# A change to a kernel

A Trainium2 kernel in raw Bass. Each change is traced through the code before it is run; then its result is given, and at the end why.

## The inputs

From the reference program:

~~~python
kernel_name = 'mk_vit_tower_d1_tok_img256_r4_248e32'
~~~

The reference program's inputs, by name, type and shape:

~~~text
x: float32 [32, 64, 64, 64]
L0_tok_ln_q_w: float32 [64]
L0_tok_ln_q_b: float32 [64]
L0_tok_Wq: float32 [64, 64]
L0_tok_ln_kv_w: float32 [64]
L0_tok_ln_kv_b: float32 [64]
L0_tok_Wkv: float32 [128, 64]
L0_tok_proj_w: float32 [64, 64]
L0_tok_proj_b: float32 [64]
L0_attn_Wx: float32 [64, 128]
L0_attn_bx: float32 [128]
L0_attn_Wbc: float32 [64, 256]
L0_attn_bbc: float32 [256]
L0_attn_Wd: float32 [64, 128]
L0_attn_bd: float32 [128]
L0_attn_Wy: float32 [128, 64]
L0_attn_by: float32 [64]
L0_ffn_w1s: float32 [255, 64]
L0_ffn_b1s: float32 [255]
L0_ffn_w2s: float32 [255, 64, 64]
L0_ffn_b2s: float32 [255, 64]
~~~

## The kernel

This version passes the check below. Parts that the changes do not touch are left out, as marked.

~~~python
import numpy as np
import concourse.bass as bass
from concourse import mybir
from contextlib import ExitStack
F32 = mybir.dt.float32
F32R = mybir.dt.float32r
ALU = mybir.AluOpType
ACT = mybir.ActivationFunctionType
AX = mybir.AxisListType
P = 128
B, C, HW = 32, 64, 64
S = 4
TH = HW // S
TOK = TH * TH
NP = S * S
HEADS = 8
HD = C // HEADS
PIX = HW * HW
# ... lines 19 to 25 stand in the diff
        return ctx.enter_context(nc.sbuf_tensor(name, shape, dt))
    def bank(name):
        return ctx.enter_context(nc.psum_tensor(name, [P, CH], F32))
# ... lines 29 to 74 stand in the diff
            ("w_zeroed", "w_loaded", "w_masks", "w_scaled", "w_prod", "w_folded"))
        with nc.Block() as block:
            @block.sync
# ... lines 78 to 88 stand in the diff
            def _(pool):
                g = nc.gpsimd
                n = [0]
                def step(ins):
                    ins.then_inc(masks, 1)
                    n[0] += 1
                    pool.wait_ge(masks, n[0])
                def band(view, fill_outside, lo_base, lo_pat, lo_mul, hi_base, hi_pat, hi_mul):
                    step(g.affine_select(out=view, in_=view, compare_op=ALU.is_ge, fill=fill_outside, base=lo_base,
                                         pattern=lo_pat, channel_multiplier=lo_mul))
                    step(g.affine_select(out=view, in_=view, compare_op=ALU.is_ge, fill=fill_outside, base=hi_base,
                                         pattern=hi_pat, channel_multiplier=hi_mul))
                step(g.memset(avg[:, :], 1.0 / C))
                for m in range(2):
                    v = avg[:, C * m:C * m + C]
                    band(v, 0.0, -C * m, [[0, C]], 1, C * m + C - 1, [[0, C]], -1)
# ... lines 105 to 107 left out
                step(g.tensor_tensor(cen[:, :], cen[:, :], avg[:, :], ALU.subtract))
# ... lines 109 to 112 left out
                    band(v, 0.0, 0, [[-HD, 16]], 1, HD - 1, [[HD, 16]], -1)
                step(g.memset(msel[:, :, :], 0.0))
                for e in range(2):
                    for b in range(2):
                        v = msel[:, e, 16 * e + 8 * b:16 * e + 8 * b + 8]
                        step(g.memset(v, 1.0 / C))
                        band(v, 0.0, -C * b, [[0, 8]], 1, C * b + C - 1, [[0, 8]], -1)
                step(g.memset(e_f[:, :, :], 1.0))
                band(e_f[:, :, :], 0.0, 0, [[16 * HD, NCH], [1, P]], -HD, HD - 1, [[-16 * HD, NCH], [-1, P]], HD)
                step(g.memset(eps[:, :], EPS))
# ... lines 123 to 146 stand in the diff
                pe.wait_ge(masks, CENTRED)
                for i in range(3):
# ... lines 149 to 564 stand in the diff
LEVELS = 8
NT = TILES * 4
ROW = 144
UNITS = 12
def scan_and_logits(nc, ctx, A, h1, pay, lg):
    def sb(name, shape, dt=F32):
        return ctx.enter_context(nc.sbuf_tensor(name, shape, dt))
    def sem(name):
        return ctx.enter_context(nc.semaphore(name))
    w_p = sb("w_p", [P, 2, 4, N_ST])
    w_y = sb("w_y", [P, C])
# ... lines 576 to 578 left out
    avg = sb("avg2", [P, P])
    ident = sb("ident", [P, P])
    eps = sb("eps2", [P, 1])
    xc2, sq2, r2, xc3, sq3, r3 = (sb(n, [P, TOK]) for n in ("xc2", "sq2", "r2", "xc3", "sq3", "r3"))
    xn2, xn3, h2 = (sb(n, [P, 2, TOK]) for n in ("xn2", "xn3", "h2"))
    delta, mag, pos, drive, states, y = (sb(n, [P, 2 * TOK]) for n in ("delta", "mag", "pos", "drive", "states", "y"))
    decay, om = (sb(n, [P, 2, 2 * TOK]) for n in ("decay", "om"))
    def bank(name):
        return ctx.enter_context(nc.psum_tensor(name, [P, CH], F32))
    b_x, b_bc, b_d, b_l2, b_l3, b_g0, b_g1, b_y = (bank("s_" + n) for n in ("x", "bc", "d", "l2", "l3", "g0", "g1", "y"))
    zeroed, loaded, masks = (sem("w2_" + n) for n in ("zeroed", "loaded", "masks"))
    block = ctx.enter_context(nc.Block())
    LOADS, ZEROED, MASKS = 16 * 9, 4, 7
    mean2, centred2, squared2, var2, ln2, rstd2, norm2 = (sem("s2_" + n) for n in "mean centred squared var ln rstd norm".split())
    proj_b, proj_x, proj_c, proj_d = (sem("s2_proj_" + n) for n in "bxcd")
    biased, magnitude, exp_mag, log_mag, softplus, decayed, one_minus, gated, driven, scanned, gated_y, y_out, h2_ready = (sem("s2_" + n) for n in
        "biased magnitude exp_mag log_mag softplus decayed one_minus gated driven scanned gated_y y_out h2_ready".split())
    mean3, centred3, squared3, var3, ln3, rstd3, norm3 = (sem("s3_" + n) for n in "mean centred squared var ln rstd norm".split())
    h_kept, x_rows, x_kept, logits01, logits23, kept01, kept23 = (sem("s3_" + n) for n in "h_kept x_rows x_kept logits01 logits23 kept01 kept23".split())
# ... lines 598 to 610 left out
    def _(sp):
        sp.wait_ge(zeroed, 1)
        for b in range(2):
            s = slice(C * b, C * b + C)
            sp.dma_start(w_p[s, b, :, :], A["scan_weights"].rearrange("c (k n) -> c k n", k=4)).then_inc(loaded, 16)
        sp.dma_start(w_y[:, :], A["L0_attn_Wy"]).then_inc(loaded, 16)
        sp.dma_start(b1[:, 0:NODES], A["b1r"].broadcast_to([P, NODES])).then_inc(loaded, 16)
# ... lines 618 to 620 left out
        done = [0]
        def step(ins):
            ins.then_inc(masks, 1)
            done[0] += 1
            pool.wait_ge(masks, done[0])
# ... lines 626 to 631 left out
        step(g.affine_select(out=ident[:, :], in_=ident[:, :], compare_op=ALU.not_equal, fill=1.0, base=0, pattern=[[-1, P]], channel_multiplier=1))
    @block.tensor
    def _(pe):
        mm = nc.tensor.matmul
# ... lines 636 to 639 left out
        def step(k, o):
# ... lines 641 to 648 left out
            if isinstance(i, int) and i == -1:
                pe.wait_ge(loaded, LOADS)
# ... lines 651 to 658 left out
            if there(i - 1):
# ... lines 660 to 664 left out
                mm(b_l3[:, 0:TOK], avg[:, :], h2[:, 1 - q, :], start=True, stop=True).then_inc(mean3, 1)
            if there(i + 2):
                if due(i + 2):
                    pe.wait_ge(ln2, i + 2)
                mm(b_l2[:, 0:TOK], avg[:, :], h1[:, bass.ts(i + 2, TOK)], start=True, stop=True).then_inc(mean2, 1)
# ... lines 670 to 681 left out
            if there(i - 1):
                pe.wait_ge(squared3, i)
                pe.wait_ge(h_kept, i)
                mm(b_l3[:, 0:TOK], avg[:, :], sq3[:, :], start=True, stop=True).then_inc(var3, 1)
# ... lines 686 to 692 left out
            if there(i + 2):
                pe.wait_ge(squared2, i + 3)
                mm(b_l2[:, 0:TOK], avg[:, :], sq2[:, :], start=True, stop=True).then_inc(var2, 1)
# ... lines 696 to 701 left out
        pe.wait_ge(masks, MASKS)
        sweep(pe, step)
    @block.scalar
    def _(act):
        a = nc.scalar
        act.preload_act_table_set("natural_log_exp_and_others")
        act.dma_start(b_p[:, 0:4], A["scan_biases"]).then_inc(loaded, 16)
        for b in range(2):
            act.dma_start(b_p[C * b:C * b + C, 4:5], A["L0_attn_by"].rearrange("(c o) -> c o", o=1)).then_inc(loaded, 16)
        act.wait_ge(zeroed, 4)
        for b in range(2):
            act.dma_start(w1[C * b:C * b + C, b, 0:NODES], A["w1T"]).then_inc(loaded, 16)
        def step(k, o):
            i = 2 * k + o
            q = o % 2
            if there(i + 1):
                act.wait_ge(proj_d, i + 2)
                a.activation(delta[:, :], b_d[:, :], ACT.Identity, bias=b_p[:, 3:4]).then_inc(biased, 1)
# ... lines 720 to 722 left out
                a.activation(mag[:, :], mag[:, :], ACT.Exp, scale=-1.0).then_inc(exp_mag, 1)
# ... lines 724 to 817 left out
GRP = 32
# ... lines 819 to 824 left out
def paths_and_slots(nc, ctx, A, h1, pay, lg, bits, wt, gid, ident, rows_d):
    def sb(name, shape, dt=F32):
        return ctx.enter_context(nc.sbuf_tensor(name, shape, dt))
    def sem(name):
        return ctx.enter_context(nc.semaphore("t_" + name))
# ... lines 830 to 834 left out
    before = sb("before", [P, GRP, NT])
    first = sb("first", [P, GRP, NT])
# ... lines 837 to 842 left out
    slot, slot_i = sb("slot", [P, NT]), sb("slot_i", [P, NT], I32)
# ... lines 844 to 848 left out
    chosen, magnitudes, weight, steps, weights_done, consts, filled, zeroed, table = (sem(n) for n in
# ... lines 850 to 859 left out
        def step(ins):
            ins.then_inc(steps, 1)
            n[0] += 1
            v.wait_ge(steps, n[0])
# ... lines 864 to 926 left out
    def _(pe):
        mm = nc.tensor.matmul
# ... lines 929 to 946 left out
        def step(ins):
            ins.then_inc(consts, 1)
            n[0] += 1
            pool.wait_ge(consts, n[0])
# ... lines 951 to 955 left out
        step(g.affine_select(out=tri[:, :], in_=tri[:, :], compare_op=ALU.is_ge, fill=0.0, base=-1, pattern=[[1, P]], channel_multiplier=-1))
# ... lines 957 to 961 left out
        step(g.affine_select(out=ident[:, :], in_=ident[:, :], compare_op=ALU.not_equal, fill=1.0, base=0, pattern=[[-1, P]], channel_multiplier=1))
# ... lines 963 to 974 left out
    def _(sp):
# ... lines 976 to 983 left out
        for l in range(6):
            k, half = l // 2, l % 2
# ... lines 986 to 992 left out
        for half in range(2):
# ... lines 994 to 1011 left out
def mix_blocks(nc, ctx, lg, wt, gid, ident, rows_d, out_d):
    def sb(name, shape, dt=F32):
        return ctx.enter_context(nc.sbuf_tensor(name, shape, dt))
    def sem(name):
        return ctx.enter_context(nc.semaphore(name))
# ... lines 1017 to 1037 left out
    scaled, turned_a, turned_b, kept_a, kept_b, w_kept, mixed, mixed_kept, back, back_kept, ids_kept = (sem("m_" + n) for n in
# ... lines 1039 to 1056 left out
    def _(sp):
        def load(k, i):
            b = ROWS * k + i
            if due(b - ROWS + 1):
                sp.wait_ge(scaled, b - ROWS + 1)
                sp.wait_ge(turned_b, b - ROWS + 1)
                sp.wait_ge(ids_kept, b - ROWS + 1)
            src = rows_v[b, :, :] if isinstance(b, int) else rows_v[bass.ds(b, 1), :, :].rearrange("o p c -> (o p) c")
            sp.dma_start(rows[:, i, :], src).then_inc(rows_in[i], 16)
# ... lines 1066 to 1099 left out
        def step(k, j):
            m = TURN * k + j
            for h in range(2):
                if there(m):
                    b, i = 2 * m + h, 2 * j + h
                    g = act.value_load(gid[0:1, b:b + 1] if isinstance(b, int) else gid[0:1, bass.ds(b, 1)], min_val=0, max_val=GRP - 1)
                    if due(m - 1):
                        act.wait_ge(mixed, m - 1)
                    a.activation(w_cur[:, i % RING, :, :], wt[:, bass.ds(g, 1), :, :].rearrange("p o k c -> p (o k) c"), ACT.Copy).then_inc(w_kept, 1)
                    act.wait_ge(turned_a, b + 1)
                    a.activation(xsT[:, i % RING, 0:4, :], turned[h][0][:, :].rearrange("p (u n) -> p u n", u=4), ACT.Copy).then_inc(kept_a, 1)
            if there(m - 2):
                i = (2 * j - 4) % ROWS
                act.wait_ge(back, m - 1)
                q = k if j >= 2 else k - 1
                if due(q):
                    act.wait_ge(written[i], 16 * q)
                    act.wait_ge(written[i + 1], 16 * q)
                a.activation(orow[:, i:i + 2, :], rb[j % 2][:, 0:P].rearrange("p (b c) -> p b c", b=2), ACT.Copy).then_inc(back_kept, 1)
        steps_of(act, step, 2)
    @block.tensor
    def _(pe):
        mm = nc.tensor.matmul
# ... lines 1123 to 1174 left out
def program(nc, A, out):
    rows_d = nc.dram_tensor("rows_sorted", (NBLK * BLK, ROW), F32, kind="Internal").ap()
    with ExitStack() as top:
        h1 = top.enter_context(nc.sbuf_tensor("h1", [P, TILES * TOK], F32))
# ... lines 1179 to 1197 left out
def kernel(**inputs):
# ... lines 1199 to 1210 left out
    A = {n: nc.dram_tensor("in_" + n, a.shape, mybir.dt.from_np(a.dtype), kind="ExternalInput").ap() for n, a in arrays.items()}
# ... lines 1212 to 1215 left out
~~~

## The check

Each version is built for the chip and then run in the instruction-level simulator with its race detector on. The run must end, and the outputs must be finite and agree with the reference within bounds. A version can fail by a data race, a semaphore race, a deadlock, NaN or inf, wrong values, a read of memory that it has not written, or a refusal by the build. The simulator fills memory that was never written with NaN and refuses most reads of bytes that still belong to an earlier tile.

## Change 1, to the kernel above

~~~diff
--- before.py
+++ after.py
@@ -19,7 +19,7 @@
 TILES = B // 2
 CH = 512
 NCH = PIX // CH
-ORDER = [0, 2, 4, 6, 1, 3, 5, 7]
+ORDER = [0, 4, 2, 6, 1, 5, 3, 7]
 EPS = 1e-5
 def tokenizer(nc, ctx, A, h1):
     def sb(name, shape, dt=F32):
@@ -29,46 +29,46 @@
     def sem(name):
         return ctx.enter_context(nc.semaphore(name))
     x_v = A["x"].rearrange("(t b) c h w -> t (b c) (h w)", b=2)
-    x = sb("x_px", [P, 2, PIX])
-    x_hi = sb("x_hi", [P, 2, PIX], F32R)
-    x_lo = sb("x_lo", [P, 2, PIX], F32R)
-    x_sq = sb("x_sq", [P, NCH // 2, CH])
-    v_sb = sb("v_sb", [P, NCH, CH])
+    NX = 3
+    x = sb("x_px", [P, NX, PIX])
+    x_sq = sb("x_sq", [P, NCH, CH])
+    v_sb = sb("v_sb", [P, 2, NCH, CH])
     qk = sb("qk", [P, NCH, CH])
     va = sb("va", [P, NCH, CH])
+    half_px = sb("half_px", [P, TH, 2, HW])
+    quarter_px = sb("quarter_px", [P, TH, HW])
     pre1 = sb("pre1", [P, 1024])
     pre2 = sb("pre2", [P, TH, HW])
+    msq = sb("msq", [P, CH])
     rkv = sb("rkv", [P, CH])
-    sc = sb("sc", [P, CH])
-    ex = sb("ex", [P, CH])
-    a_hi = sb("a_hi", [P, CH], F32R)
-    a_lo = sb("a_lo", [P, CH], F32R)
+    a_sb = sb("a_sb", [P, CH])
     mx = sb("mx", [P, 2 * TH])
     sm = sb("sm", [P, 2 * TH])
     rc = sb("rc", [P, 2 * TH])
-    px_sum = sb("px_sum", [P, TOK])
-    q4 = sb("q4", [P, TH, HW])
+    q4 = sb("q4", [P, 2, TH, HW])
     rs2 = sb("rs2", [P, 2 * TOK])
     rq = sb("rq", [P, TOK])
     qs = sb("qs", [P, TOK])
     w_ld = sb("w_ld", [P, 4, P])
     w_sc = sb("w_sc", [P, 3, P])
-    w_hi = sb("w_hi", [P, 2, P], F32R)
-    w_lo = sb("w_lo", [P, 2, P], F32R)
+    w_kv = sb("w_kv", [P, 2, P])
+    w_out = sb("w_out", [P, P])
     gq = sb("gq", [P, P])
     vec = sb("vec", [P, 8])
     avg = sb("avg", [P, P])
+    avg_px = sb("avg_px", [P, P])
     cen = sb("cen", [P, P])
     sel = sb("sel", [P, 2, 32])
     msel = sb("msel", [P, 2, 32])
     e_f = va[:, 0:2, :].rearrange("p a (b m) -> p (a b) m", m=P)
-    e_r = sb("e_r", [P, NCH, P], F32R)
+    e_sw = sb("e_sw", [P, NCH, P])
     eps = sb("eps", [P, 1])
     b_k = [bank(f"b_k{i}") for i in range(2)]
-    b_w = [bank(f"b_w{i}") for i in range(2)]
-    b_s, b_m, b_q, b_b = bank("b_s"), bank("b_m"), bank("b_q"), bank("b_b")
-    x_in = [sem("x_in0"), sem("x_in1")]
-    LOADS, CENTRED, MASKS = 16 * 4, 8, 32
+    b_v = [bank(f"b_v{i}") for i in range(2)]
+    b_a = [bank(f"b_a{i}") for i in range(2)]
+    b_s, b_x = bank("b_s"), bank("b_x")
+    x_in = [sem(f"x_in{i}") for i in range(NX)]
+    LOADS, CENTRED, MASKS = 16 * 6, 8, 32
     with ExitStack() as wctx:
         wsem = lambda n: wctx.enter_context(nc.semaphore(n))
         zeroed, loaded, masks, scaled, prod, folded = (wsem(n) for n in
@@ -78,11 +78,15 @@
             def _(sp):
                 for b in range(2):
                     sp.dma_start(vec[C * b:C * b + C, 0:5], A["tok_vectors"]).then_inc(loaded, 16)
-                sp.wait_ge(zeroed, 1)
+                sp.dma_start(x[:, 0, :], x_v[0, :, :]).then_inc(x_in[0], 16)
+                sp.wait_ge(zeroed, 2)
                 for b in range(2):
                     s = slice(C * b, C * b + C)
-                    sp.dma_start(w_ld[s, :, s], A["tok_weights"].rearrange("c (k d) -> c k d", k=4)).then_inc(loaded, 16)
-                for t in range(2):
+                    o = slice(C * (1 - b), C * (1 - b) + C)
+                    w = A["tok_weights"].rearrange("c (k d) -> c k d", k=4)
+                    sp.dma_start(w_ld[s, :, s], w).then_inc(loaded, 16)
+                    sp.dma_start(w_out[o, s], w[:, 3, :]).then_inc(loaded, 16)
+                for t in range(1, NX):
                     sp.dma_start(x[:, t, :], x_v[t, :, :]).then_inc(x_in[t], 16)
                 sp.wait_ge(loaded, LOADS)
             @block.gpsimd
@@ -123,24 +127,24 @@
             @block.vector
             def _(v):
                 nc.vector.memset(w_ld[:, :, :], 0.0).then_inc(zeroed, 1)
+                nc.vector.memset(w_out[:, :], 0.0).then_inc(zeroed, 1)
                 v.wait_ge(loaded, LOADS)
                 v.wait_ge(masks, CENTRED)
                 for i, w in ((0, 0), (1, 2), (2, 2)):
                     nc.vector.tensor_scalar(w_sc[:, i, :], w_ld[:, i, :], vec[:, w:w + 1], None, ALU.mult).then_inc(scaled, 1)
+                nc.vector.tensor_scalar(avg_px[:, :], avg[:, :], 1.0 / NP, None, ALU.mult).then_inc(folded, 1)
                 v.wait_ge(prod, 1)
                 for i in range(2):
-                    nc.vector.tensor_copy(w_hi[:, i, :], b_k[0][:, P * (i + 1):P * (i + 2)]).then_inc(folded, 1)
-                nc.vector.tensor_scalar(gq[:, :], b_k[0][:, 0:P], C ** -0.5, None, ALU.mult).then_inc(folded, 1)
+                    nc.vector.tensor_copy(w_kv[:, i, :], b_k[0][:, P * (i + 1):P * (i + 2)]).then_inc(folded, 1)
+                nc.vector.tensor_scalar(gq[:, :], b_k[0][:, 0:P], C ** -0.5 / NP, None, ALU.mult).then_inc(folded, 1)
                 nc.vector.tensor_scalar(vec[:, 5:6], b_k[1][:, 0:1], C ** -0.5, None, ALU.mult).then_inc(folded, 1)
                 nc.vector.tensor_copy(vec[:, 6:7], b_k[1][:, 1:2]).then_inc(folded, 1)
-                v.wait_ge(folded, 5)
-                for i in range(2):
-                    nc.vector.tensor_tensor(w_lo[:, i, :], b_k[0][:, P * (i + 1):P * (i + 2)], w_hi[:, i, :].bitcast(F32),
-                                            ALU.subtract).then_inc(folded, 1)
                 v.wait_ge(prod, 2)
-                nc.vector.tensor_tensor(vec[:, 7:8], b_w[0][:, 0:1], vec[:, 4:5], ALU.add).then_inc(folded, 1)
+                nc.vector.tensor_tensor(vec[:, 7:8], b_v[0][:, 0:1], vec[:, 4:5], ALU.add).then_inc(folded, 1)
                 v.wait_ge(masks, MASKS)
-                nc.vector.tensor_copy(e_r[:, :, :], e_f[:, :, :]).then_inc(folded, 1)
+                for b in range(2):
+                    s, o = slice(C * b, C * b + C), slice(C * (1 - b), C * (1 - b) + C)
+                    nc.vector.tensor_copy(e_sw[:, :, s], e_f[:, :, o]).then_inc(folded, 1)
             @block.tensor
             def _(pe):
                 pe.wait_ge(scaled, 3)
@@ -149,416 +153,378 @@
                     nc.tensor.matmul(b_k[0][:, P * i:P * (i + 1)], cen[:, :], w_sc[:, i, :], start=True, stop=True)
                 nc.tensor.matmul(b_k[1][:, 0:1], w_ld[:, 0, :], vec[:, 1:2], start=True, stop=True)
                 nc.tensor.matmul(b_k[1][:, 1:2], w_ld[:, 2, :], vec[:, 3:4], start=True, stop=True).then_inc(prod, 1)
-                pe.wait_ge(folded, 7)
-                nc.tensor.matmul(b_w[0][:, 0:1], w_ld[:, 3, :], vec[:, 6:7], start=True, stop=True).then_inc(prod, 1)
+                pe.wait_ge(folded, 6)
+                nc.tensor.matmul(b_v[0][:, 0:1], w_ld[:, 3, :], vec[:, 6:7], start=True, stop=True).then_inc(prod, 1)
     names = (
-        "split_hi split_lo squared pooled pooled_copied pooled_squared pooled_biased q_moments q_mean_sq q_var q_ln "
-        "q_rstd q_product q_scaled q_ready moments square_sums kv_mean_sq kv_var kv_clamped kv_ln kv_rstd k_product "
-        "qk_ready scores scores_scaled scores_max scores_shifted exps exp_sum exp_recip exps_scaled weights weights_hi "
-        "weights_lo a_spread va_ready v_product v_copied halved quartered attn_out h1_ready")
+        "px_halved px_quartered pooled pooled_squared pooled_biased q_moments q_mean_sq q_var q_ln q_rstd q_product "
+        "q_scaled q_ready squared moments square_sums kv_mean_sq kv_var kv_clamped kv_ln kv_rstd kv_product v_copied "
+        "qk_ready scores scores_scaled scores_max scores_shifted exps exp_sum exp_recip exps_scaled weights "
+        "a_spread va_ready halved quartered attn_out h1_ready")
     done = {n: sem(n) for n in names.split()}
-    def tile(k, o):
-        return 2 * k + o, o % 2
     block = ctx.enter_context(nc.Block())
-    STEADY = (TILES - 2) // 2
+    def px(t, j, s=slice(0, P)):
+        return x[s, t % NX, CH * j:CH * j + CH]
+    LO, HI = slice(0, C), slice(C, P)
     @block.sync
     def _(sp):
-        def load(k, o):
-            t, par = tile(k, o)
-            sp.dma_start(x[:, par, :], x_v[t, :, :] if isinstance(t, int) else x_v[bass.ds(t, 1), :, :].rearrange("o p n -> (o p) n")).then_inc(x_in[par], 16)
-        def reload(k, o):
-            t, par = tile(k, o)
-            sp.wait_ge(done["split_lo"], 2 * t - 2)
-            sp.wait_ge(done["pooled"], 2 * t - 2)
-            sp.wait_ge(done["square_sums"], 2 * t - 2)
-            load(k, o)
-        with sp.Fori(1, STEADY + 1) as k:
-            reload(k, 0)
-            reload(k, 1)
+        for t in range(NX, TILES):
+            sp.wait_ge(done["kv_product"], NCH * (t - NX + 1))
+            sp.wait_ge(done["moments"], t - NX + 1)
+            sp.wait_ge(done["squared"], 4 * (t - NX + 1))
+            sp.wait_ge(done["px_halved"], 2 * (t - NX + 1))
+            sp.dma_start(x[:, t % NX, :], x_v[t, :, :]).then_inc(x_in[t % NX], 16)
     @block.scalar
     def _(act):
         a = nc.scalar
-        def split(k, o, half):
-            t, par = tile(k, o)
-            s = slice(half * PIX // 2, (half + 1) * PIX // 2)
-            a.activation(x_hi[:, par, s], x[:, par, s], ACT.Copy).then_inc(done["split_hi"], 1)
-        def square(k, o, half, part, first=False):
-            t, par = tile(k, o)
-            if part == 0 and not (first and half == 0):
-                act.wait_ge(done["square_sums"], 2 * t + half)
-            src = x[:, par, :].rearrange("p (j e n) -> p j e n", e=2, n=CH)[:, 2 * part:2 * part + 2, half, :]
-            a.activation(x_sq[:, 2 * part:2 * part + 2, :], src, ACT.Square).then_inc(done["squared"], 1)
-        def q_front(k, o):
-            t, par = tile(k, o)
-            act.wait_ge(done["pooled"], 2 * t + 2)
-            src = px_sum[:, :]
-            a.activation(rs2[:, 0:TOK], src, ACT.Copy, scale=1.0 / NP).then_inc(done["pooled_copied"], 1)
-            a.activation(rs2[:, TOK:2 * TOK], src, ACT.Square, scale=1.0 / NP).then_inc(done["pooled_squared"], 1)
-            a.activation(h1[:, bass.ts(t, TOK)], src, ACT.Identity, scale=1.0 / NP, bias=vec[:, 7:8]).then_inc(done["pooled_biased"], 1)
-        def q_moment(k, o):
-            t, par = tile(k, o)
+        def square(t, part):
+            if part == 0:
+                act.wait_ge(x_in[t % NX], 16 * (t // NX + 1))
+                if t > 0:
+                    act.wait_ge(done["square_sums"], t)
+            a.activation(x_sq[:, 2 * part:2 * part + 2, :], x[:, t % NX, 1024 * part:1024 * part + 1024].rearrange("p (j n) -> p j n", n=CH),
+                         ACT.Square).then_inc(done["squared"], 1)
+        def q_front(t):
+            act.wait_ge(done["pooled"], t + 1)
+            if t > 0:
+                act.wait_ge(done["q_moments"], t)
+            a.activation(rs2[:, TOK:2 * TOK], rs2[:, 0:TOK], ACT.Square, scale=NP ** -0.5).then_inc(done["pooled_squared"], 1)
+            a.activation(h1[:, TOK * t:TOK * t + TOK], rs2[:, 0:TOK], ACT.Identity, scale=1.0 / NP, bias=vec[:, 7:8]).then_inc(done["pooled_biased"], 1)
+        def q_moment(t):
             act.wait_ge(done["q_moments"], t + 1)
-            a.activation(rq[:, :], b_b[:, 0:TOK], ACT.Square).then_inc(done["q_mean_sq"], 1)
-        def q_back(k, o):
-            t, par = tile(k, o)
+            if t > 0:
+                act.wait_ge(done["q_scaled"], t)
+            a.activation(rq[:, :], b_x[:, 0:TOK], ACT.Square).then_inc(done["q_mean_sq"], 1)
+        def q_back(t):
             act.wait_ge(done["q_var"], t + 1)
             a.activation(rq[:, :], rq[:, :], ACT.Ln, bias=eps[:, :]).then_inc(done["q_ln"], 1)
             act.wait_ge(done["q_ln"], t + 1)
             a.activation(rq[:, :], rq[:, :], ACT.Exp, scale=-0.5).then_inc(done["q_rstd"], 1)
-        def q_final(k, o):
-            t, par = tile(k, o)
+        def q_final(t):
             act.wait_ge(done["q_scaled"], t + 1)
-            a.activation(q4[:, :, :].rearrange("p h (w s) -> p (h w) s", s=S),
+            if t > 1:
+                act.wait_ge(done["qk_ready"], NCH * (t - 1))
+            a.activation(q4[:, t % 2, :, :].rearrange("p h (w s) -> p (h w) s", s=S),
                          qs[:, :].rearrange("p (n s) -> p n s", s=1).broadcast_to([P, TOK, S]),
                          ACT.Identity, bias=vec[:, 5:6]).then_inc(done["q_ready"], 1)
-        def kv_mean(k, o):
-            t, par = tile(k, o)
+        def kv_mean(t):
             act.wait_ge(done["moments"], t + 1)
-            a.activation(rkv[:, :], b_m[:, :], ACT.Square).then_inc(done["kv_mean_sq"], 1)
-        def kv_rstd(k, o):
-            t, par = tile(k, o)
+            if t > 0:
+                act.wait_ge(done["kv_var"], t)
+            a.activation(msq[:, :], b_x[:, :], ACT.Square).then_inc(done["kv_mean_sq"], 1)
+        def kv_rstd(t):
             act.wait_ge(done["kv_var"], t + 1)
             a.activation(rkv[:, :], rkv[:, :], ACT.Relu).then_inc(done["kv_clamped"], 1)
             act.wait_ge(done["kv_clamped"], t + 1)
             a.activation(rkv[:, :], rkv[:, :], ACT.Ln, bias=eps[:, :]).then_inc(done["kv_ln"], 1)
             act.wait_ge(done["kv_ln"], t + 1)
             a.activation(rkv[:, :], rkv[:, :], ACT.Exp, scale=-0.5).then_inc(done["kv_rstd"], 1)
-        def copy_v(k, o, n):
-            t, par = tile(k, o)
-            act.wait_ge(done["v_product"], NCH * t + n + 1)
-            a.activation(v_sb[:, n, :], b_w[n % 2][:, :], ACT.Copy).then_inc(done["v_copied"], 1)
-        def softmax_exp(k, o):
-            t, par = tile(k, o)
+        def copy_v(t, n):
+            act.wait_ge(done["kv_product"], NCH * t + n + 1)
+            if t > 1:
+                act.wait_ge(done["va_ready"], NCH * (t - 2) + n + 1)
+            a.activation(v_sb[:, t % 2, n, :], b_v[n % 2][:, :], ACT.Copy).then_inc(done["v_copied"], 1)
+        def softmax_exp(t):
             act.wait_ge(done["scores_shifted"], 2 * t + 2)
-            a.activation(ex[:, :], sc[:, :], ACT.Exp).then_inc(done["exps"], 1)
-        def prepare(k, o, first=False):
-            t, par = tile(k, o)
-            act.wait_ge(x_in[par], 16 * (k + o // 2 + 1))
-            if not (first or isinstance(t, int) and t < 2):
-                act.wait_ge(done["v_product"], NCH * (t - 1))
-            split(k, o, 0)
-            split(k, o, 1)
-        def step(k, o, last=False):
-            if not last:
-                prepare(k, o + 1)
-            kv_mean(k, o)
-            if not last:
-                square(k, o + 1, 0, 0)
-                square(k, o + 1, 0, 1)
-            kv_rstd(k, o)
-            copy_v(k, o, 0)
-            copy_v(k, o, 1)
-            if not last:
-                q_front(k, o + 1)
-            copy_v(k, o, 2)
-            copy_v(k, o, 3)
-            if not last:
-                q_moment(k, o + 1)
-            softmax_exp(k, o)
-            copy_v(k, o, 4)
-            copy_v(k, o, 5)
-            if not last:
-                q_back(k, o + 1)
-            if not last:
-                square(k, o + 1, 1, 0)
-            copy_v(k, o, 6)
-            if not last:
-                q_final(k, o + 1)
-            copy_v(k, o, 7)
-            if not last:
-                square(k, o + 1, 1, 1)
+            a.activation(b_s[:, :], b_s[:, :], ACT.Exp).then_inc(done["exps"], 1)
+        def period(t):
+            copy_v(t, 0)
+            copy_v(t, 1)
+            if t > 0:
+                softmax_exp(t - 1)
+            kv_mean(t)
+            copy_v(t, 2)
+            copy_v(t, 3)
+            if t + 1 < TILES:
+                q_front(t + 1)
+            kv_rstd(t)
+            copy_v(t, 4)
+            copy_v(t, 5)
+            if t + 1 < TILES:
+                q_moment(t + 1)
+                square(t + 1, 0)
+                square(t + 1, 1)
+                q_back(t + 1)
+            copy_v(t, 6)
+            copy_v(t, 7)
+            if t + 1 < TILES:
+                q_final(t + 1)
+                square(t + 1, 2)
+                square(t + 1, 3)
         act.preload_act_table_set("natural_log_exp_and_others")
-        prepare(0, 0, first=True)
-        q_front(0, 0)
-        for part in range(2):
-            square(0, 0, 0, part, first=True)
-        q_moment(0, 0)
-        q_back(0, 0)
-        q_final(0, 0)
-        for part in range(2):
-            square(0, 0, 1, part)
-        step(0, 0)
-        with act.Fori(0, STEADY) as k:
-            step(k, 1)
-            step(k, 2)
-        step(STEADY, 1, last=True)
+        q_front(0)
+        q_moment(0)
+        q_back(0)
+        q_final(0)
+        for part in range(4):
+            square(0, part)
+        for t in range(TILES):
+            period(t)
+        softmax_exp(TILES - 1)
     @block.gpsimd
     def _(pool):
         g = nc.gpsimd
-        def split(k, o, half, first=False):
-            t, par = tile(k, o)
-            s = slice(half * PIX // 2, (half + 1) * PIX // 2)
-            if half == 0 and not first:
-                pool.wait_ge(done["v_product"], NCH * (t - 1))
-            pool.wait_ge(done["split_hi"], 2 * t + half + 1)
-            g.tensor_tensor(x_lo[:, par, s], x[:, par, s], x_hi[:, par, s].bitcast(F32), ALU.subtract).then_inc(done["split_lo"], 1)
-        def fold(k, o, half, first=False):
-            t, par = tile(k, o)
-            pool.wait_ge(done["va_ready"], NCH * t + 4 * half + 4)
-            v = va[:, 4 * half:4 * half + 4, :].rearrange("p j (h s w) -> p (j h) s w", s=S, w=HW)
+        def pool_px(t):
+            pool.wait_ge(x_in[t % NX], 16 * (t // NX + 1))
+            v = x[:, t % NX, :].rearrange("p (h s w) -> p h s w", s=S, w=HW)
+            H2 = TH // 2
+            for h in range(2):
+                s = slice(H2 * h, H2 * h + H2)
+                if t > 0:
+                    pool.wait_ge(done["px_quartered"], 2 * (t - 1) + h + 1)
+                g.tensor_tensor(half_px[:, s, :, :], v[:, s, 0:2, :], v[:, s, 2:4, :], ALU.add).then_inc(done["px_halved"], 1)
+            for h in range(2):
+                s = slice(H2 * h, H2 * h + H2)
+                pool.wait_ge(done["px_halved"], 2 * t + h + 1)
+                if t > 0:
+                    pool.wait_ge(done["pooled"], t)
+                g.tensor_tensor(quarter_px[:, s, :], half_px[:, s, 0, :], half_px[:, s, 1, :], ALU.add).then_inc(done["px_quartered"], 1)
+        def fold(t, e):
+            pool.wait_ge(done["va_ready"], NCH * t + 4 * e + 4)
+            v = va[:, 4 * e:4 * e + 4, :].rearrange("p j (h s w) -> p (j h) s w", s=S, w=HW)
             p1 = pre1[:, :].rearrange("p (g s w) -> p g s w", s=2, w=HW)
-            if not (first and half == 0):
-                pool.wait_ge(done["quartered"], 2 * t + half)
+            if t > 0 or e > 0:
+                pool.wait_ge(done["quartered"], 2 * t + e)
             g.tensor_tensor(p1, v[:, :, 0:2, :], v[:, :, 2:4, :], ALU.add).then_inc(done["halved"], 1)
-            pool.wait_ge(done["halved"], 2 * t + half + 1)
-            if half == 0 and not first:
+            pool.wait_ge(done["halved"], 2 * t + e + 1)
+            if e == 0 and t > 0:
                 pool.wait_ge(done["attn_out"], t)
-            dst = pre2[:, :, :].rearrange("p (j e h) w -> p j e h w", e=2, h=2)[:, :, half, :, :]
+            dst = pre2[:, :, :].rearrange("p (j e h) w -> p j e h w", e=2, h=2)[:, :, e, :, :]
             p1 = pre1[:, :].rearrange("p (j h s w) -> p j h s w", h=2, s=2, w=HW)
             g.tensor_tensor(dst, p1[:, :, :, 0, :], p1[:, :, :, 1, :], ALU.add).then_inc(done["quartered"], 1)
-        def step(k, o, first=False, last=False):
-            if not last:
-                split(k, o + 1, 0, first=first)
-            if not first:
-                fold(k, o - 1, 0, first=isinstance(k, int) and 2 * k + o == 1)
-                fold(k, o - 1, 1)
-            if not last:
-                split(k, o + 1, 1)
-        split(0, 0, 0, first=True)
-        split(0, 0, 1)
-        step(0, 0, first=True)
-        step(0, 1)
-        with pool.Fori(1, STEADY) as k:
-            step(k, 0)
-            step(k, 1)
-        step(STEADY, 0)
-        step(STEADY, 1, last=True)
-        fold(STEADY, 1, 0)
-        fold(STEADY, 1, 1)
+        pool_px(0)
+        for t in range(TILES):
+            if t + 1 < TILES:
+                pool_px(t + 1)
+            if t > 0:
+                fold(t - 1, 0)
+                fold(t - 1, 1)
+        fold(TILES - 1, 0)
+        fold(TILES - 1, 1)
     @block.vector
     def _(v):
         d = nc.vector
-        def pool_px(k, o, half):
-            t, par = tile(k, o)
-            if half == 0:
-                v.wait_ge(x_in[par], 16 * (k + o // 2 + 1))
-                if not (isinstance(t, int) and t == 0):
-                    v.wait_ge(done["pooled_biased"], t)
-            d.tensor_reduce(px_sum[:, half * TOK // 2:(half + 1) * TOK // 2].rearrange("p (h w) -> p h w", w=TH),
-                            x[:, par, half * PIX // 2:(half + 1) * PIX // 2].rearrange("p (h s w u) -> p h w s u", h=TH // 2, s=S, u=S),
-                            AX.XY, ALU.add).then_inc(done["pooled"], 1)
-        def qk_mul(k, o, n):
-            t, par = tile(k, o)
+        def slot(n):
+            return 4 * (n // 4) + ORDER[n] // 2
+        def pool_last(t):
+            v.wait_ge(done["px_quartered"], 2 * t + 2)
+            if t > 0:
+                v.wait_ge(done["pooled_biased"], t)
+                v.wait_ge(done["pooled_squared"], t)
+                v.wait_ge(done["q_product"], t)
+            d.tensor_reduce(rs2[:, 0:TOK], quarter_px[:, :, :].rearrange("p h (w u) -> p (h w) u", u=S), AX.X, ALU.add).then_inc(done["pooled"], 1)
+        def qk_mul(t, n):
             j = ORDER[n]
             if n == 0:
                 v.wait_ge(done["q_ready"], t + 1)
-            v.wait_ge(done["k_product"], NCH * t + n + 1)
-            if n % 4 == 0 and not (isinstance(t, int) and t == 0):
-                v.wait_ge(done["scores"], 2 * t + n // 4 - 1)
-            d.tensor_tensor(qk[:, n, :].rearrange("p (h s w) -> p h s w", s=S, w=HW),
+            v.wait_ge(done["kv_product"], NCH * t + n + 1)
+            if n % 4 == 0 and t > 0:
+                v.wait_ge(done["scores"], 2 * (t - 1) + n // 4 + 1)
+            d.tensor_tensor(qk[:, slot(n), :].rearrange("p (h s w) -> p h s w", s=S, w=HW),
                             b_k[n % 2][:, :].rearrange("p (h s w) -> p h s w", s=S, w=HW),
-                            q4[:, 2 * j:2 * j + 2, :].rearrange("p h (o w) -> p h o w", o=1).broadcast_to([P, 2, S, HW]),
+                            q4[:, t % 2, 2 * j:2 * j + 2, :].rearrange("p h (o w) -> p h o w", o=1).broadcast_to([P, 2, S, HW]),
                             ALU.mult).then_inc(done["qk_ready"], 1)
-        def va_mul(k, o, n):
-            t, par = tile(k, o)
-            v.wait_ge(done["a_spread"], NCH * t + n + 1)
+        def va_mul(t, n):
+            v.wait_ge(done["a_spread"], 4 * t + n // 2 + 1)
             if n == 0:
                 v.wait_ge(done["v_copied"], NCH * (t + 1))
-            if n % 4 == 0 and not (isinstance(t, int) and t == 0):
-                v.wait_ge(done["halved"], 2 * t - 1 + n // 4)
-            d.tensor_tensor(va[:, n, :], b_w[n % 2][:, :], v_sb[:, n, :], ALU.mult).then_inc(done["va_ready"], 1)
-        def kv_var(k, o):
-            t, par = tile(k, o)
+            if n % 4 == 0 and t > 0:
+                v.wait_ge(done["halved"], 2 * (t - 1) + n // 4 + 1)
+            d.tensor_tensor(va[:, slot(n), :], b_a[n % 2][:, :], v_sb[:, t % 2, n, :], ALU.mult).then_inc(done["va_ready"], 1)
+        def kv_var(t):
             v.wait_ge(done["kv_mean_sq"], t + 1)
-            v.wait_ge(done["square_sums"], 2 * t + 2)
-            d.tensor_tensor(rkv[:, :], b_q[:, :], rkv[:, :], ALU.subtract).then_inc(done["kv_var"], 1)
+            v.wait_ge(done["square_sums"], t + 1)
+            if t > 0:
+                v.wait_ge(done["exps_scaled"], t)
+            d.tensor_tensor(rkv[:, :], b_x[:, :], msq[:, :], ALU.subtract).then_inc(done["kv_var"], 1)
         hs = lambda a, h: a[:, 256 * h:256 * h + 256].rearrange("p (s w u) -> p s w u", s=S, u=S)
         hb = lambda a, h: a[:, TH * h:TH * h + TH].rearrange("p (a w u) -> p a w u", a=1, u=1).broadcast_to([P, S, TH, S])
-        def softmax_a(k, o):
-            t, par = tile(k, o)
+        def softmax_a(t):
             v.wait_ge(done["scores"], 2 * t + 2)
             v.wait_ge(done["kv_rstd"], t + 1)
-            d.tensor_tensor(sc[:, :], b_s[:, :], rkv[:, :], ALU.mult).then_inc(done["scores_scaled"], 1)
+            d.tensor_tensor(b_s[:, :], b_s[:, :], rkv[:, :], ALU.mult).then_inc(done["scores_scaled"], 1)
             v.wait_ge(done["scores_scaled"], t + 1)
             d.tensor_reduce(mx[:, :].rearrange("p (h w) -> p h w", w=TH),
-                            sc[:, :].rearrange("p (h s w u) -> p h w s u", h=2, s=S, u=S), AX.XY, ALU.max).then_inc(done["scores_max"], 1)
+                            b_s[:, :].rearrange("p (h s w u) -> p h w s u", h=2, s=S, u=S), AX.XY, ALU.max).then_inc(done["scores_max"], 1)
             v.wait_ge(done["scores_max"], t + 1)
             for h in range(2):
-                d.tensor_tensor(hs(sc, h), hs(sc, h), hb(mx, h), ALU.subtract).then_inc(done["scores_shifted"], 1)
-        def softmax_b(k, o, first=False, last=False):
-            t, par = tile(k, o)
+                d.tensor_tensor(hs(b_s, h), hs(b_s, h), hb(mx, h), ALU.subtract).then_inc(done["scores_shifted"], 1)
+        def softmax_b(t):
             v.wait_ge(done["exps"], t + 1)
             d.tensor_reduce(sm[:, :].rearrange("p (h w) -> p h w", w=TH),
-                            ex[:, :].rearrange("p (h s w u) -> p h w s u", h=2, s=S, u=S), AX.XY, ALU.add).then_inc(done["exp_sum"], 1)
+                            b_s[:, :].rearrange("p (h s w u) -> p h w s u", h=2, s=S, u=S), AX.XY, ALU.add).then_inc(done["exp_sum"], 1)
             v.wait_ge(done["exp_sum"], t + 1)
+            d.tensor_tensor(b_s[:, :], b_s[:, :], rkv[:, :], ALU.mult).then_inc(done["exps_scaled"], 1)
             d.reciprocal(rc[:, :], sm[:, :]).then_inc(done["exp_recip"], 1)
-            d.tensor_tensor(ex[:, :], ex[:, :], rkv[:, :], ALU.mult).then_inc(done["exps_scaled"], 1)
-            if not last:
-                q_scale(k, o + 1)
             v.wait_ge(done["exps_scaled"], t + 1)
             v.wait_ge(done["exp_recip"], t + 1)
+            if t > 0:
+                v.wait_ge(done["a_spread"], 4 * t)
             for h in range(2):
-                d.tensor_tensor(hs(ex, h), hs(ex, h), hb(rc, h), ALU.mult).then_inc(done["weights"], 1)
-            v.wait_ge(done["weights"], 2 * t + 2)
-            if not first:
-                v.wait_ge(done["a_spread"], NCH * t)
-            d.tensor_copy(a_hi[:, :], ex[:, :]).then_inc(done["weights_hi"], 1)
-            v.wait_ge(done["weights_hi"], t + 1)
-            d.tensor_tensor(a_lo[:, :], ex[:, :], a_hi[:, :].bitcast(F32), ALU.subtract).then_inc(done["weights_lo"], 1)
-        def q_var(k, o):
-            t, par = tile(k, o)
+                d.tensor_tensor(hs(a_sb, h), hs(b_s, h), hb(rc, h), ALU.mult).then_inc(done["weights"], 1)
+        def q_var(t):
             v.wait_ge(done["q_mean_sq"], t + 1)
-            d.scalar_tensor_tensor(rq[:, :], rq[:, :], -1.0, b_b[:, TOK:2 * TOK], ALU.mult, ALU.add).then_inc(done["q_var"], 1)
-        def q_scale(k, o):
-            t, par = tile(k, o)
+            d.scalar_tensor_tensor(rq[:, :], rq[:, :], -1.0, b_x[:, TOK:2 * TOK], ALU.mult, ALU.add).then_inc(done["q_var"], 1)
+        def q_scale(t):
             v.wait_ge(done["q_rstd"], t + 1)
             v.wait_ge(done["q_product"], t + 1)
-            d.tensor_tensor(qs[:, :], b_b[:, 0:TOK], rq[:, :], ALU.mult).then_inc(done["q_scaled"], 1)
-        def finish(k, o):
-            t, par = tile(k, o)
+            if t > 0:
+                v.wait_ge(done["q_ready"], t)
+            d.tensor_tensor(qs[:, :], b_x[:, 0:TOK], rq[:, :], ALU.mult).then_inc(done["q_scaled"], 1)
+        def finish(t):
             v.wait_ge(done["attn_out"], t + 1)
             v.wait_ge(done["pooled_biased"], t + 1)
-            dst = h1[:, bass.ts(t, TOK)]
-            d.tensor_tensor(dst, b_b[:, 0:TOK], dst, ALU.add).then_inc(done["h1_ready"], 1)
-        def step(k, o, first=False, last=False):
-            for n in range(NCH):
-                qk_mul(k, o, n)
-                if n == 1 and not last:
-                    pool_px(k, o + 1, 0)
-                if not first:
-                    va_mul(k, o - 1, n)
-                if n == 4:
-                    kv_var(k, o)
-                if n == 6 and not (isinstance(k, int) and 2 * k + o < 2):
-                    finish(k, o - 2)
-            if not last:
-                pool_px(k, o + 1, 1)
-            softmax_a(k, o)
-            if not last:
-                q_var(k, o + 1)
-            softmax_b(k, o, first=first, last=last)
-        pool_px(0, 0, 0)
-        pool_px(0, 0, 1)
-        q_var(0, 0)
-        q_scale(0, 0)
-        step(0, 0, first=True)
-        step(0, 1)
-        step(0, 2)
-        with v.Fori(1, STEADY) as k:
-            step(k, 1)
-            step(k, 2)
-        step(STEADY, 1, last=True)
+            dst = h1[:, TOK * t:TOK * t + TOK]
+            d.tensor_tensor(dst, b_x[:, 0:TOK], dst, ALU.add).then_inc(done["h1_ready"], 1)
+        def period(t):
+            nxt = t + 1 < TILES
+            if t > 0:
+                softmax_a(t - 1)
+            qk_mul(t, 0)
+            qk_mul(t, 1)
+            if t > 0:
+                softmax_b(t - 1)
+            qk_mul(t, 2)
+            qk_mul(t, 3)
+            if nxt:
+                pool_last(t + 1)
+            kv_var(t)
+            if t > 0:
+                va_mul(t - 1, 0)
+                va_mul(t - 1, 1)
+            qk_mul(t, 4)
+            qk_mul(t, 5)
+            if nxt:
+                q_var(t + 1)
+            if t > 0:
+                va_mul(t - 1, 2)
+                va_mul(t - 1, 3)
+            qk_mul(t, 6)
+            qk_mul(t, 7)
+            if nxt:
+                q_scale(t + 1)
+            if t > 1:
+                finish(t - 2)
+            if t > 0:
+                for n in range(4, NCH):
+                    va_mul(t - 1, n)
+        pool_last(0)
+        q_var(0)
+        q_scale(0)
+        for t in range(TILES):
+            period(t)
+        softmax_a(TILES - 1)
+        softmax_b(TILES - 1)
+        finish(TILES - 2)
         for n in range(NCH):
-            va_mul(STEADY, 1, n)
-            if n == 4:
-                finish(STEADY, 0)
-        finish(STEADY, 1)
+            va_mul(TILES - 1, n)
+        finish(TILES - 1)
     @block.tensor
     def _(pe):
         mm = nc.tensor.matmul
-        def px(buf, par, j):
-            return buf[:, par, CH * j:CH * j + CH]
-        def three(dst, w, par, j):
-            mm(dst, w_hi[:, w, :], px(x_hi, par, j), start=True, stop=False)
-            mm(dst, w_lo[:, w, :], px(x_hi, par, j), start=False, stop=False)
-            return mm(dst, w_hi[:, w, :], px(x_lo, par, j), start=False, stop=True)
-        def k_mm(k, o, n):
-            t, par = tile(k, o)
+        def kv(t, n):
+            j, i = ORDER[n], n % 2
             if n == 0:
-                pe.wait_ge(done["split_lo"], 2 * t + 2)
-            if not (isinstance(t, int) and t == 0 and n < 2):
-                pe.wait_ge(done["qk_ready"], NCH * t + n - 1)
-            three(b_k[n % 2][:, :], 0, par, ORDER[n]).then_inc(done["k_product"], 1)
-        def v_mm(k, o, n, first=False):
-            t, par = tile(k, o)
-            if n < 2:
-                if not first:
-                    pe.wait_ge(done["va_ready"], NCH * (t - 1) + 7 + n)
-            else:
-                pe.wait_ge(done["v_copied"], NCH * t + n - 1)
-            three(b_w[n % 2][:, :], 1, par, ORDER[n]).then_inc(done["v_product"], 1)
-        def spread(k, o, n):
-            t, par = tile(k, o)
-            if n == 0:
-                pe.wait_ge(done["weights_lo"], t + 1)
-            if n < 2:
-                pe.wait_ge(done["v_copied"], NCH * t + 7 + n)
-            else:
-                pe.wait_ge(done["va_ready"], NCH * t + n - 1)
-            mm(b_w[n % 2][:, :], e_r[:, ORDER[n], :], a_hi[:, :], start=True, stop=False)
-            mm(b_w[n % 2][:, :], e_r[:, ORDER[n], :], a_lo[:, :], start=False, stop=True).then_inc(done["a_spread"], 1)
-        def scores(k, o, e):
-            t, par = tile(k, o)
+                pe.wait_ge(x_in[t % NX], 16 * (t // NX + 1))
+            m = NCH * t + n
+            if m > 1:
+                pe.wait_ge(done["qk_ready"], m - 1)
+                pe.wait_ge(done["v_copied"], m - 1)
+            mm(b_k[i][LO, :], w_kv[LO, 0, LO], px(t, j, LO), start=True, stop=True)
+            mm(b_v[i][HI, :], w_kv[LO, 1, LO], px(t, j, LO), start=True, stop=True)
+            mm(b_v[i][LO, :], w_kv[HI, 1, HI], px(t, j, HI), start=True, stop=True)
+            mm(b_k[i][HI, :], w_kv[HI, 0, HI], px(t, j, HI), start=True, stop=True).then_inc(done["kv_product"], 1)
+        def spread(t, i):
+            if i == 0:
+                pe.wait_ge(done["weights"], 2 * t + 2)
+            m = NCH * t + 2 * i
+            if m > 0:
+                pe.wait_ge(done["va_ready"], m)
+            lo, hi = ORDER[2 * i], ORDER[2 * i + 1]
+            mm(b_a[0][LO, :], e_sw[LO, lo, LO], a_sb[LO, :], start=True, stop=True)
+            mm(b_a[0][HI, :], e_sw[LO, lo, HI], a_sb[LO, :], start=True, stop=True)
+            mm(b_a[1][LO, :], e_sw[HI, hi, LO], a_sb[HI, :], start=True, stop=True)
+            mm(b_a[1][HI, :], e_sw[HI, hi, HI], a_sb[HI, :], start=True, stop=True).then_inc(done["a_spread"], 1)
+        def scores(t, e):
             pe.wait_ge(done["qk_ready"], NCH * t + 4 * e + 4)
-            if e == 0 and not (isinstance(t, int) and t == 0):
-                pe.wait_ge(done["scores_scaled"], t)
+            if e == 0 and t > 0:
+                pe.wait_ge(done["weights"], 2 * t)
             for c in range(4):
                 i = mm(b_s[32 * c:32 * c + 32, :], sel[:, e, :], qk[:, 4 * e + c, :], start=e == 0, stop=e == 1)
             i.then_inc(done["scores"], 1)
-        def sums(k, o, e):
-            t, par = tile(k, o)
-            pe.wait_ge(done["squared"], 4 * t + 2 * e + 2)
-            if e == 0 and not (isinstance(t, int) and t == 0):
+        def mean(t):
+            if t > 1:
+                pe.wait_ge(done["h1_ready"], t - 1)
+            if t == 0:
+                pe.wait_ge(done["q_scaled"], 1)
+            for e in range(2):
+                for c in range(4):
+                    i = mm(b_x[32 * c:32 * c + 32, :], msel[:, e, :], px(t, 2 * c + e), start=e == 0, stop=e == 1)
+            i.then_inc(done["moments"], 1)
+        def square_sum(t):
+            pe.wait_ge(done["squared"], 4 * t + 4)
+            pe.wait_ge(done["kv_mean_sq"], t + 1)
+            for e in range(2):
+                for c in range(4):
+                    i = mm(b_x[32 * c:32 * c + 32, :], msel[:, e, :], x_sq[:, 2 * c + e, :], start=e == 0, stop=e == 1)
+            i.then_inc(done["square_sums"], 1)
+        def q_moments(t):
+            pe.wait_ge(done["pooled_squared"], t + 1)
+            pe.wait_ge(done["pooled"], t + 1)
+            if t > 0:
                 pe.wait_ge(done["kv_var"], t)
-            for c in range(4):
-                i = mm(b_m[32 * c:32 * c + 32, :], msel[:, e, :], px(x, par, 2 * c + e), start=e == 0, stop=e == 1)
-            if e == 1:
-                i.then_inc(done["moments"], 1)
-            for c in range(4):
-                i = mm(b_q[32 * c:32 * c + 32, :], msel[:, e, :], x_sq[:, c, :], start=e == 0, stop=e == 1)
-            i.then_inc(done["square_sums"], 1)
-        def q_moments(k, o):
-            t, par = tile(k, o)
-            pe.wait_ge(done["pooled_squared"], t + 1)
-            pe.wait_ge(done["pooled_copied"], t + 1)
-            if not (isinstance(t, int) and t < 3):
-                pe.wait_ge(done["h1_ready"], t - 2)
-            if not (isinstance(t, int) and t == 0):
-                pe.wait_ge(done["q_scaled"], t)
-            mm(b_b[:, :], avg[:, :], rs2[:, :], start=True, stop=True).then_inc(done["q_moments"], 1)
-        def q_mm(k, o):
-            t, par = tile(k, o)
+            mm(b_x[:, :], avg_px[:, :], rs2[:, :], start=True, stop=True).then_inc(done["q_moments"], 1)
+        def q_mm(t):
             pe.wait_ge(done["q_var"], t + 1)
-            mm(b_b[:, 0:TOK], gq[:, :], rs2[:, 0:TOK], start=True, stop=True).then_inc(done["q_product"], 1)
-        def out_mm(k, o, scaled):
-            t, par = tile(k, o)
+            mm(b_x[:, 0:TOK], gq[:, :], rs2[:, 0:TOK], start=True, stop=True).then_inc(done["q_product"], 1)
+        def out_mm(t, scaled):
             pe.wait_ge(done["quartered"], 2 * t + 2)
             pe.wait_ge(done["q_scaled"], scaled)
-            if not (isinstance(t, int) and t == 0):
+            if t == TILES - 2:
+                pe.wait_ge(done["kv_var"], TILES)
+            if t == TILES - 1:
                 pe.wait_ge(done["h1_ready"], t)
             p2 = pre2[:, :, :].rearrange("p h (w u) -> p (h w) u", u=S)
             for u in range(S):
-                i = mm(b_b[:, 0:TOK], w_ld[:, 3, :], p2[:, :, u], start=u == 0, stop=u == S - 1)
+                i = mm(b_x[:, 0:TOK], w_out[:, :], p2[:, :, u], start=u == 0, stop=u == S - 1)
             i.then_inc(done["attn_out"], 1)
-        def step(k, o, first=False, last=False):
-            for n in range(NCH):
-                if n == 5:
-                    scores(k, o, 0)
-                k_mm(k, o, n)
-                if n == 1:
-                    sums(k, o, 1)
-                if not first:
-                    spread(k, o - 1, n)
-            if not last:
-                sums(k, o + 1, 0)
-            v_mm(k, o, 0, first=first)
-            v_mm(k, o, 1, first=first)
-            scores(k, o, 1)
-            v_mm(k, o, 2)
-            v_mm(k, o, 3)
-            if not last:
-                q_moments(k, o + 1)
-            v_mm(k, o, 4)
-            v_mm(k, o, 5)
-            if not last:
-                q_mm(k, o + 1)
-            v_mm(k, o, 6)
-            v_mm(k, o, 7)
-            if not first:
-                out_mm(k, o - 1, 2 * k + o + (1 if last else 2))
-        q_moments(0, 0)
-        sums(0, 0, 0)
-        q_mm(0, 0)
-        step(0, 0, first=True)
-        step(0, 1)
-        step(0, 2)
-        with pe.Fori(1, STEADY) as k:
-            step(k, 1)
-            step(k, 2)
-        step(STEADY, 1, last=True)
-        for n in range(NCH):
-            spread(STEADY, 1, n)
-        out_mm(STEADY, 1, TILES)
+        def period(t):
+            nxt = t + 1 < TILES
+            if t > 0:
+                scores(t - 1, 1)
+            kv(t, 0)
+            kv(t, 1)
+            mean(t)
+            kv(t, 2)
+            kv(t, 3)
+            square_sum(t)
+            if t > 0:
+                spread(t - 1, 0)
+            kv(t, 4)
+            kv(t, 5)
+            if nxt:
+                q_moments(t + 1)
+            if t > 0:
+                spread(t - 1, 1)
+            scores(t, 0)
+            kv(t, 6)
+            kv(t, 7)
+            if t > 0:
+                spread(t - 1, 2)
+            if nxt:
+                q_mm(t + 1)
+            if t > 1:
+                out_mm(t - 2, min(t + 2, TILES))
+            if t > 0:
+                spread(t - 1, 3)
+        q_moments(0)
+        q_mm(0)
+        for t in range(TILES):
+            period(t)
+        scores(TILES - 1, 1)
+        out_mm(TILES - 2, TILES)
+        for i in range(4):
+            spread(TILES - 1, i)
+        out_mm(TILES - 1, TILES)
 U32 = mybir.dt.uint32
 N_ST = 128
 NODES = 255
~~~

### Trace

1. The diff, hunk by hunk.
 - `ORDER` becomes [0,4,2,6,1,5,3,7].
 - Buffers: `x` has three slots. The hi/lo splits go. `half_px`, `quarter_px`, `msq`, `a_sb`, `w_kv`, `w_out`, `avg_px` and `e_sw` arrive. `x_sq`, `v_sb` and `q4` double.
 - PSUM: `b_k`, `b_v`, `b_a` (two each), `b_s`, `b_x`. `LOADS` is 96.
 - Setup: two memsets on `zeroed`, `w_out` loads, `avg_px`, `e_sw`.
 - All five engine bodies are unrolled over 16 tiles. Means, square sums, q moments, q product and attention output share the one bank `b_x`.

2. Space. Before, the three `x` buffers took 96 KiB; now `x` takes 48. Growth is `x_sq` +8, `v_sb` +16, `half_px` 8, `quarter_px` 4, `q4` +4 and small buffers, so the tokenizer shrinks. Banks are 2+2+2+1+1 = 8, as before. Space closes.

3. Setup counts. Loads are two for `vec`, two for `w_ld` and two for `w_out`: 96, equal to `LOADS`. Does `w_out` get its load after its memset? `sp.wait_ge(zeroed, 2)` covers both memsets. `folded`: `avg_px` 1, `w_kv` 2 and 3, `gq` 4, `vec[:,5]` 5, `vec[:,6]` 6, so `pe.wait_ge(folded, 6)` covers `vec[:, 6:7]`. `avg` is finished by mask step 5, inside `CENTRED` = 8. These close.

4. Index sense of the swap. `slot(n)` gives 0,2,1,3,4,6,5,7, so slot 4e+c holds chunk 2c+e, which `scores` and `fold` expect. The `ORDER` pairs (0,4),(2,6),(1,5),(3,7) put rows 16j of `lo` below 64 and of `hi` at 64 or above, matching `a_sb[LO]` and `a_sb[HI]`. V of batch 0 lands in `b_v[i][HI]`; `e_sw` swaps columns the same way and `w_out[o, s]` swaps back. Scales: `rs2` holds a sum of 16, `avg_px` divides by 16, the square carries 1/16, and `gq` carries 1/16. The values agree.

5. Row tiles in one bank. `kv` writes `b_k[i][LO]` from rows LO and `b_k[i][HI]` from rows HI. The Trainium skill's PSUM page reports the collision measured for different row tiles in one bank × quadrant; here the quadrants are 0-1 and 2-3. The same page also cites a vendor guide that forbids different row tiles the same bank at once. That leaves a small doubt about the chip, and no printed line removes it.

6. Operands. Vector instructions on `b_s` take one PSUM input with `rkv`, `mx` or `rc` from SBUF, and write float32. The Pool instructions that the diff rewrites touch only `x`, `half_px`, `quarter_px`, `va`, `pre1` and `pre2`, all SBUF. Legal.

7. Buffer reuse. `x` slot reload waits for `kv_product`, `moments`, `squared` and `px_halved` of tile t-3. `rs2[:, 0:TOK]` waits for `q_product` t. `b_s` is rewritten by `scores(t, 0)` only after `weights` 2t. `b_a` is rewritten after `va_ready` m. `v_sb[t % 2]` waits for the `va_ready` of tile t-2. Each is closed by its own wait.

8. `b_x`, period 0. `mean(0)` waits `q_scaled` 1, so `q_scale(0)` has read. `square_sum(0)` waits `kv_mean_sq` 1. `q_moments(1)` waits `kv_var` 1. `q_mm(1)` waits `q_var` 2, which itself followed `q_mean_sq` 2. All ordered.

9. `b_x`, period 1. Does anything hold `mean(1)` behind `q_scale(1)`, which reads `b_x[:, 0:TOK]`? Neither branch of `mean` applies at t = 1. Before it PE passes `scores(0, 1)` (qk_ready 8) and `kv(1, 1)` (m = 9: qk_ready 8, v_copied 8). On the vector queue `q_scale(1)` comes after `qk_mul(0, 7)`, the eighth `qk_ready`, so that wait does not cover it. No other wait does. This is an unordered overwrite of a read. In time, the four matmuls of `kv(1, 1)` each stream 512 columns between the eighth `qk_ready` and `mean(1)`, while `q_scale(1)` is one 256-element instruction, so the read would normally finish first.

10. `b_x`, period 2. `mean(2)` runs `if t > 1: pe.wait_ge(done["h1_ready"], t - 1)`, which needs `h1_ready` ≥ 1. The only increment is in `finish`. Vector calls `if t > 1: finish(t - 2)`, so `finish(0)` is in vector period 2 and starts with `v.wait_ge(done["attn_out"], t + 1)`, which is `attn_out` ≥ 1. The only increment of `attn_out` is in `out_mm`, which PE calls as `if t > 1: out_mm(t - 2, ...)`. So `out_mm(0)` is in PE period 2, after `kv(2, 7)` and thus after `mean(2)` on the same queue.

11. Could periods 0 or 1 already have supplied it? At t = 0 and t = 1 the guards `t > 1` are false on both engines, and the prologue holds only `q_moments(0)` and `q_mm(0)`. So `h1_ready` is 0 when PE arrives. PE waits for vector, and vector waits for a PE matmul queued behind that wait. The circle is closed on every schedule. A middle trip has the same shape: `mean(8)` needs 7, while periods up to 7 end with `finish(5)`, which is 6.

12. Does execution reach that point? In period 1, `square_sum(1)` needs `squared` 8, supplied at the end of scalar period 0 after `q_final(1)`. `spread(0, 0)` needs `weights` 2, from `softmax_b(0)` in vector period 1, fed by `softmax_exp(0)` after `copy_v(1, 1)`. `q_moments(2)` needs `kv_var` 2 and `pooled` 3, both from vector period 1. `fold(0, ...)` follows `pool_px(2)`, whose load was issued in setup. Nothing blocks sooner, so PE arrives at `mean(2)`.

13. Weighing. Two faults stand: the unordered `b_x` access at `mean(1)`, which a detector of pure ordering could report first, and the wait at `mean(2)` that cannot be met on any schedule. The second is certain; the first depends on whether the detector flags accesses that do not overlap in time. The forecast is a hang at `mean(2)`, with a data race on `b_x` as the main alternative.

Verdict before the run: it deadlocks (chance of passing: 2 in 100).

### Result

The version failed with a data race.

~~~text
PsumBankConflict: PSUM bank conflict (core 0): PE WRITE(b_x) and the earlier DVE READ(b_x) both use PSUM bank 7, partitions 0-31, and nothing orders them: the earlier instruction is DVE instruction #29 and engine PE is only synchronized with DVE instructions through #28.
Prior Instruction I-1494 : DVE TensorTensor wait:S[q_ready]>=1 out=[dt.float32@qs_set:[[256, 128], [1, 256]]] in=[dt.float32@b_x_set:[[512, 128], [1, 256]], dt.float32@rq_set:[[256, 128], [1, 256]]] op=AluOpType.mult  update:S[q_scaled]++1
Current Instruction I-2731 :  PE Matmult out=[dt.float32@b_x_set:[[512, 32], [1, 512]]] in=[dt.float32@x_px_set+4096:[[12288, 128], [1, 512]], dt.float32@msel_set:[[64, 128], [1, 32]]] start_tensor_calc=True stop_tensor_calc=False tile_size=(128, 32) tile_position=(0, 0) 
Prior Instruction Traceback:
  File 
~~~

## Trying a fix

Step 9 found this fault. DVE instruction #29 is `q_scale(1)`, which waits for `q_ready` >= 1; `x_px_set+4096` is slot 1, hence `mean(1)`. PE is synchronized only through #28, `qk_mul(0, 7)`. Steps 10 to 12 hold too: `mean` waits for one `h1_ready` too many.

~~~diff
--- before.py
+++ after.py
@@ -453,8 +453,8 @@
             i.then_inc(done["scores"], 1)
         def mean(t):
-            if t > 1:
-                pe.wait_ge(done["h1_ready"], t - 1)
-            if t == 0:
-                pe.wait_ge(done["q_scaled"], 1)
+            if t > 2:
+                pe.wait_ge(done["h1_ready"], t - 2)
+            else:
+                pe.wait_ge(done["q_scaled"], t + 1)
             for e in range(2):
                 for c in range(4):
~~~

Tiles 0 to 2 now wait for `q_scale(t)`, the last reader of `b_x`. From tile 3 on, `h1_ready` t-2 names `finish(t - 3)`, whose `out_mm(t - 3)` PE issued one period earlier, so the circle opens. In the tail, `spread(14, 1)` orders `out_mm(13)` after `kv_var(15)`, and `quartered` 30 orders `out_mm(14)` after `finish(13)`. The remaining risk is a fault in values or in later tiles, which no run has reached yet. Chance of passing: 85 in 100.

The patched version passed the check.

The run confirms that both the unordered access and the wait that could not be met are gone through all 16 tiles; the patched version was not run on a chip. The patch cures the fault, and all that it takes away from `mean(1)` is the chance to overwrite `b_x` before `q_scale(1)` has read it. In `out_mm`, the tail orders rest on indirect waits: `kv_var` for `out_mm(13)` and `h1_ready` 14 for `out_mm(14)` could be stated directly.

## Why change 1 failed

A TensorE write into a shared bank must be ordered after the last read there on another engine. A wait that counts that read's increment does this, and so does one that counts the increment of a later compute instruction on the same queue, as `h1_ready` does for `q_scale(t)` from `mean(3)` on. An earlier `qk_ready` on the vector queue does not cover it. Before the change, means and square sums had `b_m` and `b_q`, apart from `b_b`.

The second rule: a wait on PE may count only `finish` calls whose `out_mm` PE has already issued.

On a chip nothing orders the pair either. The Trainium skill's PSUM page says that a TensorE write meeting a VectorE read in one bank and quadrant raises an error and spoils the read. Whether the two would overlap in time is not run.

The trace in hindsight. Step 9 saw that neither branch of `mean` applies at `t = 1`, yet step 13 ranked the race below the hang, because it "depends on whether the detector flags accesses that do not overlap in time". Step 9 had leaned on time: four matmuls of `kv(1, 1)` against one 256-element instruction. The check names a race detector, and duration does not order such a pair. `mean(1)` is issued on PE a whole period before `mean(2)`, so an order fault there is met first.

Steps 10 to 12 stand by the code, but the run stopped earlier, so that hang is not run. In the patched version `mean(3)` is the first to wait on `h1_ready`, for 1, after period 2 has issued `out_mm(0)`.

Step 12's "Nothing blocks sooner" is right about blocking but passed over the race already on the page. Step 8's orders hold.

To carry over. When several results are moved into one PSUM bank, check for each writer at each trip, the first ones included, that some wait covers the last reader on every other engine. An unordered pair at an earlier trip ranks ahead of a later hang, however short the read.
